# A change to a kernel

A Trainium2 kernel in raw Bass. Each change is traced through the code before it is run; then its result is given, and at the end why.

## The inputs

From the reference program:

~~~python
kernel_name = 'mk_xattn_ffn_d2_seqx_r4_6a32d1'
~~~

The reference program's inputs, by name, type and shape:

~~~text
x: float32 [2, 1024, 256]
ctx_1024: float32 [2, 154, 256]
fside_BxSxS2_0: float32 [2, 1024, 154]
mask_BxSxS2_ik0: int32 [2, 1024, 154]
L0_xattn_wq: float32 [256, 256]
L0_xattn_bq: float32 [256]
L0_xattn_wk: float32 [256, 256]
L0_xattn_bk: float32 [256]
L0_xattn_wv: float32 [256, 256]
L0_xattn_bv: float32 [256]
L0_xattn_wo: float32 [256, 256]
L0_xattn_bo: float32 [256]
L0_ffn_gate_w: float32 [8, 256]
L0_ffn_wg: float32 [8, 1024, 256]
L0_ffn_wu: float32 [8, 1024, 256]
L0_ffn_wd: float32 [8, 256, 1024]
L1_xattn_Wq: float32 [256, 256]
L1_xattn_bq: float32 [256]
L1_xattn_Wk: float32 [256, 256]
L1_xattn_bk: float32 [256]
L1_xattn_Wv: float32 [256, 256]
L1_xattn_bv: float32 [256]
L1_xattn_beta_risk: float32 []
L1_xattn_beta_prio: float32 []
L1_xattn_beta_impl: float32 []
L1_ffn_Wg: float32 [8, 256]
L1_ffn_W1: float32 [8, 256, 1024]
L1_ffn_W2: float32 [8, 512, 256]
~~~

## The kernel

This version passes the check below. Parts that the changes do not touch are left out, as marked.

~~~python
from contextlib import ExitStack
import concourse.bass as bass
from concourse import mybir
ALU = mybir.AluOpType
ACT = mybir.ActivationFunctionType
AX = mybir.AxisListType.X
F32, F16, BF16 = mybir.dt.float32, mybir.dt.float16, mybir.dt.bfloat16
I32, U32 = mybir.dt.int32, mybir.dt.uint32
P = 128
D = 256
KC = D // P
H = 16
DK = D // H
B = 2
E = 8
TOP = 2
N = 2048
NT = N // P
GT = 4
NG = NT // GT
GW = GT * P
SK = 154
KM = P
KR = SK - KM
QW = 32
VW = 2 * DK + 1
PENALTY = -1e30
BLK = 256
REGION = N + BLK
MAXBLK = N * TOP // BLK + E
AHEAD = MAXBLK + 2
TB_ROW, TB_PAD = 16, 48
TB_PACKED = 64
PACK = 32
CH = 1024
# ... lines 36 to 41 stand in the diff
    def __call__(self, ins):
        self.n += 1
        ins.then_inc(self.sem, 1)
    def settle(self):
        self.eng.wait_ge(self.sem, self.n)
def two_layers(nc, a, out):
    with ExitStack() as ctx:
        def sb(name, shape, dt=F32):
            return ctx.enter_context(nc.sbuf_tensor(name, shape, dt))
        sems = {}
        def S(name):
            if name not in sems:
                sems[name] = ctx.enter_context(nc.semaphore(name))
            return sems[name]
# ... lines 56 to 65 stand in the diff
        keys = sb("keys", [P, B * 2 * H * SK], F16)
        expo = sb("expo", [P, 2 * 4 * GW], F16)
        queries = sb("queries", [P, 2 * KC * GW], F16)
# ... lines 69 to 71 left out
        def part(arena, at, shape, dt=F32, rows=P):
            size = 1
            for n in shape[1:]:
                size *= n
            width = size * (1 if dt in (F16, BF16) else 2)
            v = arena[0:rows, at:at + width]
            if dt != F16:
                v = v.bitcast(dt)
            if len(shape) > 2:
                names = "abcdef"[:len(shape) - 1]
                v = v.rearrange("p (" + " ".join(names) + ") -> p " + " ".join(names), **dict(zip(names[1:], shape[2:])))
            return v, at + width
# ... lines 84 to 90 left out
        iota = sb("iota", [P, AHEAD])
        iota8 = iota[:, 0:8]
        head_of = sb("head_of", [P, 8], F16)
        quad_of = sb("quad_of", [P, 4], F16)
# ... lines 95 to 101 stand in the diff
        slot0 = sb("slot0", [P, 2, WS], F16)
        early = slot0[:, 0, :]
        ctxT, at = part(early, 0, [P, B, KC, SK])
        ctxR, at = part(early, at, [P, B, KC, 4, QW])
# ... lines 106 to 115 left out
        qs0, at = part(slot0[:, 1, :], 0, [P, 8 * GW], F16)
        v_tmp, at = part(slot0[:, 1, :], at, [P, D])
        v_hl, at = part(slot0[:, 1, :], at, [P, 2, D], F16)
# ... lines 119 to 125 left out
        mask_raw, at = part(inbox, 0, [P, GT, SK], I32)
        maskT_raw, at = part(inbox, at, [P, GW], I32)
        maskR_raw, at = part(inbox, at, [QW, GW], I32, rows=QW)
        penalties = sb("penalties", [P, NT * SK], F16)
# ... lines 130 to 138 left out
        ctx1, at = part(heads, 0, [P, B, KC, SK])
        folded, at = part(heads, at, [P, B, KC, SK])
        bq_rep, at = part(heads, at, [P, KC, P])
        v1r, _ = part(heads, at, [QW, B, D], rows=QW)
        v1m, at = part(turned_masks, 0, [P, B, D])
# ... lines 144 to 153 left out
        xTr, at = part(qs1, 0, [P, KC, GW])
        for n in ("Wk", "Wv"):
            w_sb[n], at = part(qs1, at, [P, KC, D])
        q_hi, at = part(queries, 0, [P, KC, GW], F16)
        q_lo, at = part(queries, at, [P, KC, GW], F16)
# ... lines 159 to 161 left out
        p_hi, at = part(probs, 0, [P, 20, GW], F16)
        p_lo, _ = part(probs, at, [P, 20, GW], F16)
        o_lo, at = part(heads, 0, [P, 2, 8, DK])
        o_sum, at = part(heads, at, [P, 2, 8, DK])
        o_n, at = part(heads, at, [P, GT, D])
        rden = sb("rden", [P, 2, 8])
        oT, at = part(heads, at, [P, 2, D])
        att, at = part(expo, 0, [P, 2, GT, SK])
        k1T, _ = part(expo, at, [P, B, KC, SK])
        pT, at = part(queries, 0, [P, GW])
        pTr, at = part(queries, at, [QW, GW], rows=QW)
# ... lines 173 to 175 left out
        passed, at = part(queries, 0, [1, AHEAD, E], rows=1)
        skipped, at = part(queries, at, [1, E], rows=1)
        row_of, at = part(queries, at, [1, AHEAD], rows=1)
# ... lines 179 to 186 stand in the diff
        dv = sb("dv", [P, GT])
        ev = sb("ev", [P, GT])
        dn = sb("dn", [P, GT])
# ... lines 190 to 193 left out
        ohp = sb("ohp", [P, NT, TOP, E])
        posk = sb("posk", [P, GT, TOP])
        drop = sb("drop", [P, GT, TOP])
# ... lines 197 to 206 stand in the diff
        over = sb("over", [P, E, 7])
        nblk = sb("nblk", [P, E])
        lem = sb("lem", [P, E, E])
        blk_end = sb("blk_end", [P, E])
        table = [sb("table0", [1, 96], I32), sb("table1", [1, 96], I32)]
        stage, _ = part(inbox, 0, [P, STAGES, CH])
        slot1, at = part(probs, 0, [P, 2, WS], F16)
        w_hl = [slot0, slot1]
# ... lines 215 to 221 stand in the diff
        class Layer:
            pass
        L = [Layer(), Layer()]
        for n, l in enumerate(L):
# ... lines 226 to 235 stand in the diff
            l.up_col = lambda kc, c, n=n: ((2048, 512)[n] + kc * 1024 + c * P)
            l.down_at = (4096, 2048)[n]
            l.beside = (([0], [1], [2], [3], [4, 5]), ([0], [1, 2], []))[n]
# ... lines 239 to 243 left out
        L[0].chunks = [(a[w], 1024 * i, 2048 * n + 1024 * i) for n, w in enumerate(("wg", "wu", "wd")) for i in range(2)]
        L[1].chunks = [(a["W1"], 0, 0), (a["W1"], 1024, 1024), (a["W2"], 0, 2048)]
        def wait_counted(eng, sem, value):
            eng.wait_ge(sem, value)
            eng.sem_inc(S("counted"), 1)
        block = ctx.enter_context(nc.Block())
        @block.sync
        def _(sp):
# ... lines 252 to 256 left out
            sp.dma_start(x[:, 0:GT, :], a["x"][0:GW, :].rearrange("(t p) d -> p t d", p=P)).then_inc(S("ld_x0"), 16)
            sp.dma_start(w_sb["wq"][:, :, :], a["wq"].rearrange("(k p) n -> p k n", p=P)).then_inc(S("ld_wq"), 16)
            def load_masks(g):
                b, q0 = g // 2, (g % 2) * GW
                sp.dma_start(mask_raw[:, :, :], a["mask"][g * GW:(g + 1) * GW, :].rearrange("(t p) s -> p t s", p=P)).then_inc(S("ld_mask"), 16)
                sp.dma_start(maskT_raw[:, :], a["maskT"][b, 0:KM, q0:q0 + GW]).then_inc(S("ld_mask"), 16)
                sp.dma_start(maskR_raw[0:KR, :], a["maskT"][b, KM:SK, q0:q0 + GW]).then_inc(S("ld_mask"), 16)
            load_masks(0)
            sp.dma_start(x[:, GT:2 * GT, :], a["x"][GW:2 * GW, :].rearrange("(t p) d -> p t d", p=P)).then_inc(S("ld_x1"), 16)
            sp.dma_start(w_sb["wv"][:, :, :], a["wv"].rearrange("(k p) n -> p k n", p=P)).then_inc(S("ld_v"), 16)
            sp.dma_start(brow["bv"][:, :], a["bv"].unsqueeze(0).broadcast_to([P, D])).then_inc(S("ld_v"), 16)
            def stack_keys(b):
# ... lines 269 to 274 left out
                for row, i in enumerate((0, 1, 0)):
                    for half in range(2):
                        to = slice(64 * half + DK * row, 64 * half + DK * (row + 1))
# ... lines 278 to 300 left out
            for g in (2, 3):
                sp.dma_start(x[:, g * GT:(g + 1) * GT, :],
                             a["x"][g * GW:(g + 1) * GW, :].rearrange("(t p) d -> p t d", p=P)).then_inc(S(f"ld_x{g}"), 16)
# ... lines 304 to 310 left out
            sp.dma_start(bo_f[:, :], a["bo"].unsqueeze(0).broadcast_to([P, D])).then_inc(S("ld_bo"), 16)
            stack_keys(1)
            sp.wait_ge(S("mask_used"), 3 * 3)
# ... lines 314 to 324 stand in the diff
                total = sp.value_load(table[l.n][0:1, 8:9], min_val=1, max_val=MAXBLK)
                wait_counted(sp, S(l.r + "_added"), total + 1)
            def fetch(l, e, n):
                src, col, _ = l.chunks[n]
                k = len(l.chunks)
                if isinstance(e, int):
                    if e * k + n >= STAGES:
                        sp.wait_ge(S(f"w_ready{l.n}"), e * k + n - STAGES + 1)
                    w = src[e]
                else:
                    sp.wait_ge(S(f"w_ready{l.n}"), e * k + n - STAGES + 1)
                    w = src[bass.ds(e, 1), :, :].rearrange("e p n -> (e p) n")
                sp.dma_start(stage[:, n % STAGES, :], w[:, col:col + CH]).then_inc(S(f"staged_{n}"), 16)
            def clear_padding(l):
                def clear(e, signal):
                    row = sp.value_load(table[l.n][0:1, bass.ds(e + TB_PAD, 1)], min_val=0, max_val=E * REGION - BLK)
                    sp.dma_start(rows[bass.ds(row, BLK), :].rearrange("(p s) d -> p (s d)", p=P),
                                 zeros[:, :].bitcast(F16)).then_inc(S(signal), 16)
                sp.wait_ge(S(l.r + "_table"), 1)
                clear(0, l.r + "_padded_first")
                with sp.Fori(1, E) as e:
                    clear(e, l.r + "_padded")
# ... lines 347 to 368 left out
            sp.dma_start(brow["Bv"][:, :], a["Bv"].unsqueeze(0).broadcast_to([P, D])).then_inc(S("ld_kv1"), 16)
            for n in range(STAGES, k0):
                fetch(L[0], 1, n)
            with sp.Fori(2, E) as e:
# ... lines 373 to 379 stand in the diff
                    added(L[0])
                    for g in range(NG):
                        sp.dma_start(x[:, g * GT:(g + 1) * GT, :],
                                     attended[g * GW:(g + 1) * GW, :].rearrange("(t p) d -> p t d", p=P)).then_inc(S(f"ld_x{g}"), 16)
            for g in range(NG):
# ... lines 385 to 391 stand in the diff
            added(L[1])
        @block.gpsimd
        def _(pool):
# ... lines 395 to 398 left out
            ch(pool.affine_select(out=ident[:, :], in_=ident[:, :], compare_op=ALU.not_equal, fill=1.0, base=0,
                                  pattern=[[-1, P]], channel_multiplier=1))
            ch(pool.affine_select(out=earlier[:, :], in_=identb[:, :], compare_op=ALU.is_gt, fill=0.0, base=0,
                                  pattern=[[1, P]], channel_multiplier=-1))
# ... lines 403 to 408 left out
            ch(pool.tensor_copy(iota[:, :], iota_i[:, :]))
            ch.settle()
            ch(pool.tensor_scalar(thr[:, :], iota8[:, 1:8], float(BLK), None, ALU.mult))
# ... lines 412 to 420 stand in the diff
            pool.memset(k_rest[:, :, :, :].rearrange("p b r k -> p (b r k)").bitcast(F32), 0.0).then_inc(S("k_blank"), 1)
# ... lines 422 to 424 left out
            def spread_bias():
# ... lines 426 to 439 left out
                pool.tensor_tensor(bo3[:, :], bo_r[:, :], bo_p[2][:, :], ALU.add).then_inc(S("bo_set"), 1)
            for g in range(NG):
                pool.wait_ge(S("ld_mask"), 48 * (g + 1))
# ... lines 443 to 449 stand in the diff
                if g < 2:
                    pool.memset((qs0, qs1)[g][:, :].bitcast(F32), 0.0).then_inc(S("q_blank"), 1)
            def low_parts(l, e, slot, chunks):
                k = len(l.chunks)
# ... lines 454 to 467 stand in the diff
                    for hf in range(2):
                        pool.indirect_dma_start(
                            out=l.sums, out_offset=bass.IndirectOffsetOnAxis(ap=row_to[:, hf:hf + 1], axis=0),
                            in_=yb[:, hf, :], in_offset=None, bounds_check=N - 1, oob_is_err=False,
                            compute_op=ALU.add).then_inc(S(r + "_stored"), 16)
                    pool.wait_ge(S(r + "_stored"), g * 32 + 32)
                    pool.sem_inc(S(r + "_added"), 1)
            def scale_phi():
                pool.wait_ge(S("ld_phi"), 64)
                ch(pool.tensor_tensor(betas[:, 3:4], betas[:, 0:1], betas[:, 1:2], ALU.add))
                ch.settle()
                ch(pool.tensor_tensor(betas[:, 3:4], betas[:, 3:4], betas[:, 2:3], ALU.subtract))
                ch.settle()
                pool.tensor_scalar(phi[:, :, :], phi[:, :, :], betas[:, 3:4], None, ALU.mult).then_inc(S("phi_set"), 1)
# ... lines 482 to 496 stand in the diff
                pool.wait_ge(S(r + "_slot"), g + 1)
                for t in range(GT):
# ... lines 499 to 523 stand in the diff
                    ch.settle()
                    ins = pool.tensor_tensor(to[:, t, D:2 * D], xln[:, t, :], to[:, t, 0:D], ALU.subtract)
                    if t < GT - 1:
                        ch(ins)
                ins.then_inc(S(r + "_xp"), 1)
            spread_bias()
            for g in range(NG):
                split_rows(L[0], g)
# ... lines 532 to 557 stand in the diff
            def mm(o, l, r, start, stop, **kw):
# ... lines 559 to 769 left out
            def experts(l):
                r, tb, pairs = l.r, table[l.n], l.pairs
                def turn_block(g):
                    pe.wait_ge(S(r + "_xraw"), g * 16 + 16)
# ... lines 774 to 778 left out
                def one_block(g, wh, wl, width):
                    pe.wait_ge(S(r + "_xbT"), g + 1)
                    for j in range(pairs):
                        pe.wait_ge(S(r + "_h32"), g * pairs + j + 1)
# ... lines 783 to 793 left out
                    for c in range(l.hc):
                        if c % 2 == 0:
                            pe.wait_ge(S(r + "_h"), g * pairs + c // 2 + 3)
                        at = l.down_at + c * D
                        for hf in range(width // P):
# ... lines 799 to 801 left out
                            last = mm(o, h_lo[:, c, tk], wh[:, at:at + D], False, c == l.hc - 1)
                    last.then_inc(S(r + "_down"), 1)
                pe.sem_inc(S(r + "_xbT_ps"), 1)
# ... lines 805 to 816 stand in the diff
                            with pe.If(g + half < end):
                                one_block(g, wh, wl, BLK)
# ... lines 819 to 849 left out
            def score_tokens(n):
                turn_tokens(n)
                g = turns[n][1]
                if g:
                    pe.wait_ge(S("a1_att"), g)
# ... lines 855 to 867 left out
            def weigh_tokens(g):
                pe.wait_ge(S("a1_pT"), 2 * (g + 1))
# ... lines 870 to 875 stand in the diff
                    last = mm(o, pTr[0:KR, t * P:(t + 1) * P], v1r[0:KR, g // 2, :], False, True)
# ... lines 877 to 887 left out
            for g in range(NG):
# ... lines 889 to 892 left out
                    route_tokens(3)
# ... lines 894 to 900 stand in the diff
                    route_positions(L[1], g - 1)
# ... lines 902 to 905 left out
        def _(act):
            def x_evac(c, g, dst, bank=0):
                act.wait_ge(S(c + "_xT_ps"), g + 1)
                act.copy(dst[:, :, :], ps[:, bank:bank + 2, :]).then_inc(S(c + "_xT"), 1)
# ... lines 910 to 915 left out
            def gates(l, g):
                act.wait_ge(S(l.r + "_d"), g + 1)
                act.activation(ev[:, :], dv[:, :], ACT.Exp).then_inc(S(l.r + "_e"), 1)
# ... lines 919 to 925 stand in the diff
                    n = g * GT + t
                    ins = act.activation(xln[:, t, :], x[:, n, :], ACT.Identity, bias=nb[c][:, n:n + 1], scale=ry[c][:, n:n + 1])
                    if c != "a0" or t == GT - 1:
                        ins.then_inc(S(c + "_ln"), 1)
# ... lines 930 to 933 left out
            def rows_turned(g, tiles, bank, turned):
                cols = slice(tiles.start * P, tiles.stop * P)
                act.wait_ge(S("r0_xT_ps"), turned)
                act.copy(xT[:, :, cols], ps[:, bank:bank + 2, cols]).then_inc(S("r0_xT"), 1)
            def out_turned(g, j):
# ... lines 939 to 941 left out
                act.copy(oT[:, :, :], ps[:, out_bank(g), :]).then_inc(S("a0_oT"), 1)
            def low_outputs(g, t):
# ... lines 944 to 950 left out
                act.copy(o_lo[:, :, :, :], ps[:, at:at + 2, 0:8 * VW].rearrange("p b (h v) -> p b h v", v=VW)[:, :, :, DK + 1:VW]).then_inc(S("a0_olo"), 1)
            def maxima_turned(g):
                act.wait_ge(S("a0_mT_ps"), g + 1)
                act.copy(edge[QW:QW + 2 * H, g, :], psb[QW:QW + 2 * H, 2, 0:GW]).then_inc(S("a0_mT"), 1)
# ... lines 955 to 1017 left out
            def experts(l):
                r, pairs = l.r, l.pairs
                act.sem_inc(S(r + "_y"), 1)
                act.sem_inc(S(r + "_added"), 1)
                act.wait_ge(S(r + "_table"), 1)
                tb = table[l.n]
# ... lines 1024 to 1034 stand in the diff
                            for n in l.beside[step]:
                                high_part(l, *coming, n)
                    for j in range(pairs + 1):
# ... lines 1038 to 1041 left out
                            act.activation(s_act[:, j % 2, :], ps[:, 2 * (j % 2), :], l.act).then_inc(S(r + "_s"), 1)
                        if j:
# ... lines 1044 to 1055 stand in the diff
                                             scale=carried[:, bass.ds(g, 1), hf, 0:1].rearrange("p b d -> p (b d)"))
                    ins.then_inc(S(r + "_y"), 1)
                    split(pairs)
                def blocks_of(e, coming=None):
                    first = act.value_load(tb[0:1, bass.ds(e, 1)], min_val=0, max_val=MAXBLK - 1)
                    end = act.value_load(tb[0:1, bass.ds(e + 1, 1)], min_val=1, max_val=MAXBLK)
                    if coming:
                        one_block(first, coming)
                        with act.If(end - first - 1):
                            with act.Fori(first + 1, end) as g:
                                one_block(g)
                    else:
                        with act.Fori(first, end) as g:
                            one_block(g)
                act.wait_ge(S(r + "_padded_first"), 16)
                for n in range(2):
                    act.wait_ge(S(f"{r}_scattered{n}"), 16 * NT * TOP // 2)
# ... lines 1073 to 1084 stand in the diff
            act.wait_ge(S("kv_ps"), 4)
            act.wait_ge(S("ld_kv1"), 7 * 16)
# ... lines 1087 to 1092 left out
            def tokens_turned(n):
# ... lines 1094 to 1097 left out
                act.copy((xT if c == "a1" else xTr)[:, :, :], ps[:, 0:2, :]).then_inc(S("t1_out"), 1)
# ... lines 1099 to 1103 left out
            def weights_turned(g):
# ... lines 1105 to 1107 left out
                act.copy(pT[:, :], ps[:, 4, :]).then_inc(S("a1_pT"), 1)
                act.copy(pTr[0:KR, :], ps[0:KR, 5, :]).then_inc(S("a1_pT"), 1)
# ... lines 1110 to 1112 left out
                normalise("r1", g, g + 1)
            tokens_turned(0)
# ... lines 1115 to 1124 stand in the diff
            tokens_turned(5)
            gates(L[1], 0)
# ... lines 1127 to 1139 left out
        def _(dve):
# ... lines 1141 to 1182 left out
            for b in range(B):
                for kc in range(KC):
                    ins = dve.tensor_copy(ctxR[:, b, kc, :, 0:KR], ctxT[:, b, kc, KM:SK].unsqueeze(1).broadcast_to([P, 4, KR]))
# ... lines 1186 to 1192 left out
            for t in range(2):
                ins = dve.tensor_scalar(xln[:, t, :], x[:, t, :], mv["a0"][:, t, 0:1], ry["a0"][:, t:t + 1], ALU.subtract, ALU.mult)
# ... lines 1195 to 1197 left out
            def key_parts(b):
                for oc in range(KC):
# ... lines 1200 to 1202 left out
                    ins = dve.scalar_tensor_tensor(kt[:, oc, 1, :], kp, bk, kt[:, oc, 0, :], ALU.add, ALU.subtract)
# ... lines 1204 to 1206 left out
            def key_blocks(b, oc):
                hs = slice(8 * oc, 8 * oc + 8)
                ins = dve.tensor_tensor(k_blk[:, b, hs, :], k_parts[b][:, oc, 0, :].unsqueeze(1).broadcast_to([P, 8, SK]),
# ... lines 1210 to 1214 left out
            def value_parts(b, rem):
                vh = v_tmp[:, :].rearrange("p (h d) -> p h d", d=DK)
                to = v_rem[:, b].rearrange("p q a v -> p (q a) v") if rem else v_ext[:, b]
# ... lines 1218 to 1227 left out
                ins = dve.tensor_tensor(to[:, :, DK + 1:VW], vh, to[:, :, 0:DK], ALU.subtract)
# ... lines 1229 to 1245 left out
            def folded_keys():
# ... lines 1247 to 1249 left out
                for b in range(B):
                    ch(dve.tensor_tensor(v1m[:, b, :], ps[:, 2, b * D:(b + 1) * D], brow["Bv"][:, :], ALU.add))
                    ins = dve.tensor_tensor(v1r[0:KR, b, :], ps[0:KR, 3, b * D:(b + 1) * D], brow["Bv"][0:KR, :], ALU.add)
# ... lines 1253 to 1263 left out
                for b in range(B):
                    tb = slice(b * NT // B, (b + 1) * NT // B)
# ... lines 1266 to 1290 left out
                    dve.tensor_reduce(mx[:, t, h0:h0 + 6].rearrange("p (b h) -> p b h", b=2), v, AX, ALU.max).then_inc(S("a0_mx"), 1)
                else:
                    ch(dve.tensor_reduce(mx[:, t, h0:h0 + 3], ps[:, at, 0:3 * SK].rearrange("p (h s) -> p h s", s=SK), AX, ALU.max))
                    dve.tensor_reduce(mx[:, t, h0 + 3:h0 + 4], ps[:, at + 1, 0:SK].unsqueeze(1), AX, ALU.max).then_inc(S("a0_mx"), 1)
# ... lines 1295 to 1308 left out
            def choose(l, g):
                r = l.r
                tg = slice(g * GT, (g + 1) * GT)
# ... lines 1312 to 1319 left out
                ins = dve.tensor_tensor(dv[:, :], mx8[:, :, 1], mx8[:, :, 0], ALU.subtract)
                ch(ins)
                ch.settle()
                ins = dve.tensor_tensor(dv[:, :], dv[:, :], ry[r][:, tg], ALU.mult)
                ins.then_inc(S(r + "_d"), 1)
# ... lines 1325 to 1335 left out
                dve.tensor_tensor(cumb[:, g + 1, :], cumb[:, g, :], gsum[:, :], ALU.add).then_inc(S(r + "_sel"), 1)
            def place(l, g):
                r = l.r
                tg = slice(g * GT, (g + 1) * GT)
                dve.wait_ge(S(r + "_pos_ps"), g + 1)
                pos = l.pos(g).rearrange("p (t e) -> p t e", e=E)
                ch(dve.tensor_tensor(ohp[:, tg, :, :], oh[:, tg, :, :], pos.unsqueeze(2).broadcast_to([P, GT, TOP, E]), ALU.mult))
                ch.settle()
                ch(dve.tensor_reduce(posk[:, :, :], ohp[:, tg, :, :], AX, ALU.add))
# ... lines 1345 to 1363 stand in the diff
                dve.wait_ge(S(r + "_cnt_ps"), 1)
                ch(dve.tensor_scalar(cnt[:, :], l.pos(NG - 1)[:, 0:E], float(l.cap), None, ALU.min))
# ... lines 1366 to 1373 left out
                ch(dve.tensor_tensor(lem[:, :, :], le[:, :, :], nblk[:, :].unsqueeze(1).broadcast_to([P, E, E]), ALU.mult))
# ... lines 1375 to 1380 stand in the diff
                                     be.unsqueeze(1).broadcast_to([1, AHEAD, E]), ALU.is_ge))
                ch(dve.tensor_scalar(skipped[:, :], nblk[0:1, :], float(-BLK), float(REGION), ALU.mult, ALU.add))
# ... lines 1383 to 1393 left out
                ch(dve.scalar_tensor_tensor(row_of[:, :], iota[0:1, :], float(BLK), row_of[:, :], ALU.mult, ALU.add))
# ... lines 1395 to 1400 stand in the diff
            negate(0)
            q_low(1)
            for g in range(NG):
# ... lines 1404 to 1406 left out
                for u in range(20):
                    dve.wait_ge(S("a0_phi"), 20 * g + u + 1)
                    dve.tensor_tensor(p_lo[:, u, :], e_ring[:, u % 4, :], p_hi[:, u, :], ALU.subtract).then_inc(S("a0_plo"), 1)
# ... lines 1410 to 1420 left out
                    if g == 0 and u == 19:
                        dve.wait_ge(S("kv_ps"), 3)
                        dve.tensor_tensor(gate[:, :, :, :], gate[:, :, :, :],
                                          ps[:, 6, 0:2 * E].rearrange("p (n e) -> p n e", n=2).unsqueeze(2).broadcast_to([P, 2, KC, E]),
                                          ALU.subtract).then_inc(S("kv_done"), 1)
# ... lines 1426 to 1454 left out
            def experts(l):
                r, pairs = l.r, l.pairs
# ... lines 1457 to 1459 left out
                dve.sem_inc(S(r + "_h32"), 2)
# ... lines 1461 to 1466 stand in the diff
                        n = g * pairs + j
                        if j < pairs:
# ... lines 1469 to 1471 left out
                            dve.tensor_tensor(h32[:, j % 2, :], s_act[:, j % 2, :], ps[:, 2 * (j % 2) + 1, :], ALU.mult).then_inc(S(r + "_h32"), 1)
                        if j:
# ... lines 1474 to 1476 left out
                            dve.tensor_tensor(h_lo[:, 2 * j - 2:2 * j, :].rearrange("p c t -> p (c t)"), h32[:, (j - 1) % 2, :],
                                              h_hi[:, 2 * j - 2:2 * j, :].rearrange("p c t -> p (c t)"), ALU.subtract).then_inc(S(r + "_h"), 1)
# ... lines 1479 to 1486 left out
            def logits(g):
# ... lines 1488 to 1491 left out
                for t in range(GT):
                    n = g * GT + t
                    ins = dve.scalar_tensor_tensor(att[:, g % 2, t, :], ps[:, 2 + t // 2, (t % 2) * SK:(t % 2 + 1) * SK], ry["a1"][:, n:n + 1],
# ... lines 1495 to 1497 left out
                ins.then_inc(S("a1_att"), 1)
                ch.settle()
                dve.wait_ge(S("a1_att"), g + 1)
                ch(dve.tensor_reduce(mx1[:, g % 2, :], att[:, g % 2, :, :], AX, ALU.max))
                ch.settle()
                dve.tensor_scalar(mx1[:, g % 2, :], mx1[:, g % 2, :], -1.0, None, ALU.mult).then_inc(S("a1_nm"), 1)
            def attended_rows(g):
# ... lines 1505 to 1508 left out
                for t in range(GT):
                    n = g * GT + t
                    dve.scalar_tensor_tensor(x[:, n, :], ps[:, 6 + t // 2, (t % 2) * D:(t % 2 + 1) * D], rd1[:, t:t + 1], x[:, n, :],
                                             ALU.mult, ALU.add).then_inc(S("a1_x"), 1)
# ... lines 1513 to 1526 left out
            root_of("r1", 1, 1)
            choose(L[1], 0)
            take_logits(L[1], 1)
            logits(3)
            attended_rows(2)
            root_of("r1", 2, 1)
            place(L[1], 0)
            choose(L[1], 1)
            take_logits(L[1], 2)
            place(L[1], 1)
            attended_rows(3)
# ... lines 1538 to 1583 left out
~~~

## The check

Each version is built for the chip and then run in the instruction-level simulator with its race detector on. The run must end, and the outputs must be finite and agree with the reference within bounds. A version can fail by a data race, a semaphore race, a deadlock, NaN or inf, wrong values, a read of memory that it has not written, or a refusal by the build. The simulator fills memory that was never written with NaN and refuses most reads of bytes that still belong to an earlier tile.

## Change 1, to the kernel above

~~~diff
--- before.py
+++ after.py
@@ -36,6 +36,8 @@
 STAGES = 3
 FAR = 1 << 20
 EPS = 1e-5
+RW = 2 * D + 8
+TOKEN, SECOND, GAIN, FIRST = range(D, D + 4)
 class Chain:
     def __init__(self, eng, sem):
         self.eng, self.sem, self.n = eng, sem, 0
@@ -56,10 +58,9 @@
         ps = ctx.enter_context(nc.psum_tensor("ps", [P, 8, 512], F32))
         psh = ps[:, :, :].bitcast(F16)
         psb = ps[:, :, :].bitcast(BF16)
-        rows = nc.dram_tensor("rows", (E * REGION, 2 * D), F16, kind="Internal").ap()
+        rows = nc.dram_tensor("rows", (E * REGION, RW), F16, kind="Internal").ap()
         q_out = nc.dram_tensor("q_out", (NG, 2, D, GW), F16, kind="Internal").ap()
         k_out = nc.dram_tensor("k_out", (B, 2, D, SK), F16, kind="Internal").ap()
-        meta = [nc.dram_tensor(f"meta{n}", (E * REGION, 2), F32, kind="Internal").ap() for n in range(2)]
         attended = nc.dram_tensor("attended", (N, D), F32, kind="Internal").ap()
         WS = 6144
         probs = sb("probs", [P, 2 * 20 * GW], F16)
@@ -95,7 +96,7 @@
         m16 = sb("m16", [P, H], BF16)
         msel = sb("msel", [P, H, P], BF16)
         mselr = sb("mselr", [P, H, QW], BF16)
-        zeros = sb("zeros", [P, 512])
+        zeros = sb("zeros", [P, RW])
         thr = sb("thr", [P, 7])
         le = sb("le", [P, 8, 8])
         x = sb("x", [P, NT, D])
@@ -179,8 +180,8 @@
         in_use, at = part(queries, at, [1, AHEAD], rows=1)
         first_block, at = part(queries, at, [1, E], rows=1)
         room, at = part(queries, at, [1, E], rows=1)
-        xp = sb("xp", [P, GT, 2 * D], F16)
-        xps = [xp, part(penalties, 0, [P, GT, 2 * D], F16)[0]]
+        xps = [sb("xp", [P, GT, RW], F16), part(penalties, 0, [P, GT, RW], F16)[0]]
+        beside_row = [o[:, :, :].bitcast(F32) for o in xps]
         lg = sb("lg", [P, GT, E])
         mx8 = sb("mx8", [P, GT, 8])
         ix8 = sb("ix8", [P, GT, 8], U32)
@@ -197,10 +198,10 @@
         slotf = sb("slotf", [P, NT, TOP])
         idxf = sb("idxf", [P, NT, TOP])
         oh = sb("oh", [P, NT, TOP, E])
-        sent = sb("sent", [P, NT, TOP, 2])
-        weight, token = sent[:, :, :, 0], sent[:, :, :, 1].bitcast(I32)
-        nowhere = sb("nowhere", [P, 16, 2])
         carried = sb("carried", [P, AHEAD, 2, 2])
+        share = sb("share", [P, 2])
+        expert_of = sb("expert_of", [P, AHEAD])
+        blk_passed = sb("blk_passed", [P, AHEAD, E], BF16)
         row_to = sb("row_to", [P, 2], I32)
         slot_s = sb("slot_s", [P, NT, TOP], I32)
         cnt = sb("cnt", [P, E])
@@ -215,7 +216,7 @@
         h_hi, at = part(probs, at, [P, 8, BLK], F16)
         h_lo, at = part(probs, at, [P, 8, BLK], F16)
         s_act, at = part(probs, at, [P, 2, 2 * BLK])
-        x_raw, at = part(probs, at, [P, 2, 2 * D], F16)
+        x_raw, at = part(probs, at, [P, 2, RW], F16)
         h32, keys_at = part(keys, keys_at, [P, 2, 2 * BLK])
         xbT, keys_at = part(keys, keys_at, [P, 2, KC, BLK], F16)
         yb, keys_at = part(keys, keys_at, [P, 2, D])
@@ -226,10 +227,13 @@
             l.n, l.r = n, f"r{n}"
             l.I = (1024, 512)[n]
             l.lg = lambda g, n=n: ps[:, 6, 0:GT * E] if n else ps[:, 6 if g == NG - 1 else 0, 0:GT * E]
-            l.pos = lambda g, n=n: ps[:, 3, 320:320 + GT * E] if n else ps[:, 3 if g < 2 else 1, 0:GT * E]
+            l.pos = lambda g, n=n: ps[:, 7, 0:GT * E] if n else ps[:, 3 if g < 2 else 1, 0:GT * E]
             l.hc = l.I // P
             l.pairs = l.hc // 2
-            l.meta, l.sums = meta[n], (attended, out)[n]
+            l.sums = (attended, out)[n]
+            l.slots = (2, 4)[n]
+            l.early = l.slots - 1
+            l.w = (lambda slot: w_hl[slot], lambda slot: w_hl[slot // 2][:, :, slot % 2 * WS // 2:][:, :, 0:WS // 2])[n]
             l.cap = (N, N * TOP * 5 // 4 // E)[n]
             l.act = (ACT.Silu, ACT.Gelu)[n]
             l.gate_col = lambda kc, c, n=n: (kc * 1024 + c * P)
@@ -314,11 +318,7 @@
             load_masks(3)
             for n in range(3):
                 sp.dma_start(betas[:, n:n + 1], a["betas"][n].unsqueeze(0).broadcast_to([P, 1])).then_inc(S("ld_phi"), 16)
-            sp.wait_ge(S("nowhere_set"), 1)
             sp.wait_ge(S("zeros_set"), 1)
-            for l in L:
-                sp.dma_start(l.meta.rearrange("(p b s) d -> p b (s d)", p=P, s=16),
-                             nowhere[:, :, :].rearrange("p s d -> p (s d)").unsqueeze(1).broadcast_to([P, E * REGION // (P * 16), 32])).then_inc(S("meta_blank"), 16)
             def keep_rows(l, g, signal):
                 sp.dma_start(l.sums[g * GW:(g + 1) * GW, :].rearrange("(t p) d -> p t d", p=P), x[:, g * GT:(g + 1) * GT, :]).then_inc(S(signal), 16)
             def added(l):
@@ -373,7 +373,7 @@
                 for n in range(k0):
                     fetch(L[0], e, n)
             sp.wait_ge(S("w_ready0"), E * k0)
-            for e in range(2):
+            for e in range(L[1].early + 1):
                 for n in range(len(L[1].chunks)):
                     fetch(L[1], e, n)
                 if e == 0:
@@ -385,7 +385,7 @@
                 sp.wait_ge(S("a1_x"), GT * (g + 1))
                 keep_rows(L[1], g, "r1_kept")
             clear_padding(L[1])
-            with sp.Fori(2, E) as e:
+            with sp.Fori(L[1].early + 1, E) as e:
                 for n in range(len(L[1].chunks)):
                     fetch(L[1], e, n)
             sp.wait_ge(S("r1_kept"), 16 * NG)
@@ -412,9 +412,6 @@
             ch(pool.memset(cumb[:, 0, :], 0.0))
             pool.memset(ctxR[:, :, :, :, :], 0.0).then_inc(S("v_blanks"), 1)
             ch(pool.memset(mean[:, :], 1.0 / D))
-            ch(pool.memset(nowhere[:, :, 0], 0.0))
-            pool.memset(nowhere[:, :, 1].bitcast(I32), FAR).then_inc(S("nowhere_set"), 1)
-            pool.iota(token, pattern=[[P, NT], [0, TOP]], base=0, channel_multiplier=1).then_inc(S("tokens"), 1)
             ch.settle()
             pool.memset(edge[:, :, :].rearrange("p g t -> p (g t)").bitcast(F32), 0.0).then_inc(S("consts"), 1)
             pool.memset(k_main[:, :, :, :].rearrange("p b h k -> p (b h k)").bitcast(F32), 0.0).then_inc(S("k_blank"), 1)
@@ -443,7 +440,9 @@
                 if g == 0:
                     pool.wait_ge(S("consts"), 2)
                 if g == 1:
-                    pool.memset(zeros[:, :], 0.0).then_inc(S("zeros_set"), 1)
+                    ch(pool.memset(zeros[:, :], 0.0))
+                    ch.settle()
+                    pool.memset(zeros[:, :].rearrange("p (s d) -> p s d", s=2)[:, :, TOKEN].bitcast(I32), FAR).then_inc(S("zeros_set"), 1)
                 pool.tensor_scalar(pen[:, g * GT:(g + 1) * GT, :], mask_raw[:, :, :], 0.0, PENALTY, ALU.is_equal, ALU.mult).then_inc(S("mask_used"), 1)
                 pool.tensor_scalar(penT[:, g, :], maskT_raw[:, :], 0.0, PENALTY, ALU.is_equal, ALU.mult).then_inc(S("mask_used"), 1)
                 pool.tensor_scalar(edge[0:KR, g, :], maskR_raw[0:KR, :], 0.0, PENALTY, ALU.is_equal, ALU.mult).then_inc(S("mask_used"), 1)
@@ -454,14 +453,15 @@
                 for n in chunks:
                     at = l.chunks[n][2]
                     pool.wait_ge(S(f"w_hi{l.n}"), e * k + n + 1)
-                    pool.tensor_tensor(w_hl[slot][:, 1, at:at + CH], stage[:, n % STAGES, :], w_hl[slot][:, 0, at:at + CH],
+                    w = l.w(slot)
+                    pool.tensor_tensor(w[:, 1, at:at + CH], stage[:, n % STAGES, :], w[:, 0, at:at + CH],
                                        ALU.subtract).then_inc(S(f"w_ready{l.n}"), 1)
             def add_results(l, e):
                 tb, r = table[l.n], l.r
                 first = pool.value_load(tb[0:1, bass.ds(e, 1)], min_val=0, max_val=MAXBLK - 1)
                 end = pool.value_load(tb[0:1, bass.ds(e + 1, 1)], min_val=1, max_val=MAXBLK)
                 with pool.Fori(first, end) as g:
-                    wait_counted(pool, S(r + "_carried"), g * 16 + 16)
+                    wait_counted(pool, S(r + "_carried"), g + 1)
                     pool.tensor_copy(row_to[:, :], carried[:, bass.ds(g, 1), :, 1].bitcast(I32).rearrange("p b h -> p (b h)")).then_inc(S(r + "_to"), 1)
                     wait_counted(pool, S(r + "_to"), g + 1)
                     wait_counted(pool, S(r + "_y"), g + 2)
@@ -482,15 +482,16 @@
             def rest_of_experts(l):
                 pool.wait_ge(S(l.r + "_kept"), 16 * NG)
                 pool.wait_ge(S(l.r + "_table"), 1)
-                low_parts(l, 1, 1, range(len(l.chunks)))
-                add_results(l, 0)
-                with pool.Fori(0, E // 2 - 1) as pr:
-                    for slot in range(2):
-                        low_parts(l, pr * 2 + slot + 2, slot, range(len(l.chunks)))
-                        add_results(l, pr * 2 + slot + 1)
-                if l.n == 0:
-                    scale_phi()
-                add_results(l, E - 1)
+                n, slots = range(len(l.chunks)), l.slots
+                with pool.Fori(0, E // slots - 1) as pr:
+                    for slot in range(slots):
+                        low_parts(l, pr * slots + slot + l.early, (slot + l.early) % slots, n)
+                        add_results(l, pr * slots + slot)
+                low_parts(l, E - 1, (E - 1) % slots, n)
+                for e in range(E - slots, E):
+                    if l.n == 0 and e == E - 1:
+                        scale_phi()
+                    add_results(l, e)
             def scatter(l, g):
                 r = l.r
                 pool.wait_ge(S(r + "_xp"), g + 1)
@@ -499,25 +500,13 @@
                     for k in range(TOP):
                         pool.indirect_dma_start(
                             out=rows, out_offset=bass.IndirectOffsetOnAxis(ap=slot_s[:, g * GT + t, k:k + 1], axis=0),
-                            in_=xps[g % 2 if l.n else 0][:, t, :], in_offset=None, bounds_check=E * REGION - 1,
+                            in_=xps[g % 2][:, t, :], in_offset=None, bounds_check=E * REGION - 1,
                             oob_is_err=False).then_inc(S(f"{r}_scattered{g % 2}"), 16)
-            def scatter_weights(l, g):
-                r = l.r
-                if g == 0:
-                    pool.wait_ge(S("meta_blank"), 32)
-                    pool.wait_ge(S("tokens"), 1)
-                for t in range(GT):
-                    for k in range(TOP):
-                        pool.indirect_dma_start(
-                            out=l.meta, out_offset=bass.IndirectOffsetOnAxis(ap=slot_s[:, g * GT + t, k:k + 1], axis=0),
-                            in_=sent[:, g * GT + t, k, :], in_offset=None, bounds_check=E * REGION - 1,
-                            oob_is_err=False).then_inc(S(f"{r}_meta"), 16)
             def split_rows(l, g):
-                r, to = l.r, xps[g % 2 if l.n else 0]
-                if l.n and g >= 2:
-                    pool.wait_ge(S(f"r1_scattered{g % 2}"), 16 * GT * TOP * (g // 2))
-                if l.n == 0 and g:
-                    pool.wait_ge(S(f"r0_scattered{(g - 1) % 2}"), 16 * GT * TOP * ((g + 1) // 2))
+                r, to = l.r, xps[g % 2]
+                if g >= 2:
+                    pool.wait_ge(S(f"{r}_scattered{g % 2}"), 16 * GT * TOP * (g // 2))
+                ch(pool.iota(beside_row[g % 2][:, :, TOKEN].bitcast(I32), pattern=[[P, GT]], base=g * GW, channel_multiplier=1))
                 for t in range(GT):
                     pool.wait_ge(S(r + "_ln"), GT * g + t + 1)
                     ch(pool.tensor_copy(to[:, t, 0:D], xln[:, t, :]))
@@ -532,26 +521,20 @@
                 if g == 1:
                     low_parts(L[0], 0, 0, range(0, STAGES))
                 scatter(L[0], g)
-                if g < 2:
-                    scatter_weights(L[0], g)
                 if g == 1:
                     low_parts(L[0], 0, 0, range(STAGES, 2 * STAGES))
-            scatter_weights(L[0], 2)
-            scatter_weights(L[0], 3)
             rest_of_experts(L[0])
             low_parts(L[1], 0, 0, range(len(L[1].chunks)))
+            for e in range(1, L[1].early):
+                low_parts(L[1], e, e, range(len(L[1].chunks)))
             split_rows(L[1], 0)
             split_rows(L[1], 1)
             scatter(L[1], 0)
-            scatter_weights(L[1], 0)
             split_rows(L[1], 2)
             scatter(L[1], 1)
-            scatter_weights(L[1], 1)
             split_rows(L[1], 3)
             scatter(L[1], 2)
             scatter(L[1], 3)
-            scatter_weights(L[1], 2)
-            scatter_weights(L[1], 3)
             rest_of_experts(L[1])
         @block.tensor
         def _(pe):
@@ -805,12 +788,12 @@
                 pe.sem_inc(S(r + "_down"), 1)
                 pe.wait_ge(S(r + "_table"), 1)
                 turn_block(0)
-                with pe.Fori(0, E // 2) as pr:
-                    for slot in range(2):
-                        packed = pe.value_load(tb[0:1, bass.ds(pr * 2 + slot + TB_PACKED, 1)], min_val=0, max_val=PACK * 2 * PACK)
+                with pe.Fori(0, E // l.slots) as pr:
+                    for slot in range(l.slots):
+                        packed = pe.value_load(tb[0:1, bass.ds(pr * l.slots + slot + TB_PACKED, 1)], min_val=0, max_val=PACK * 2 * PACK)
                         first, end, half = packed // (2 * PACK), packed // 2 % PACK, packed % 2
-                        wait_counted(pe, S(f"w_ready{l.n}"), (pr * 2 + slot + 1) * len(l.chunks))
-                        wh, wl = w_hl[slot][:, 0, :], w_hl[slot][:, 1, :]
+                        wait_counted(pe, S(f"w_ready{l.n}"), (pr * l.slots + slot + 1) * len(l.chunks))
+                        wh, wl = l.w(slot)[:, 0, :], l.w(slot)[:, 1, :]
                         with pe.Fori(first, end) as g:
                             with pe.If(g + half >= end):
                                 one_block(g, wh, wl, P)
@@ -870,6 +853,8 @@
                 if g:
                     pe.wait_ge(S("a1_x"), GT * g)
                     pe.wait_ge(S("r1_lg"), g)
+                if g >= 2:
+                    pe.wait_ge(S("r1_slot"), g - 1)
                 for t in range(GT):
                     o = ps[:, 6 + t // 2, (t % 2) * D:(t % 2 + 1) * D]
                     mm(o, pT[:, t * P:(t + 1) * P], v1m[:, g // 2, :], True, False)
@@ -894,7 +879,6 @@
                 elif g == 1:
                     score_tokens(4)
                     route_tokens(5)
-                    pe.wait_ge(S("a1_att"), NG)
                     route_positions(L[1], 0)
                 else:
                     route_tokens(4 + g)
@@ -919,7 +903,7 @@
             def high_part(l, e, slot, n):
                 at = l.chunks[n][2]
                 act.wait_ge(S(f"staged_{n}"), (e + 1 + l.n * E) * 16)
-                act.copy(w_hl[slot][:, 0, at:at + CH], stage[:, n % STAGES, :]).then_inc(S(f"w_hi{l.n}"), 1)
+                act.copy(l.w(slot)[:, 0, at:at + CH], stage[:, n % STAGES, :]).then_inc(S(f"w_hi{l.n}"), 1)
             def normalise(c, g, done, tiles=range(GT)):
                 act.wait_ge(S(c + "_nb"), done)
                 for t in tiles:
@@ -1024,11 +1008,6 @@
                 def load(g):
                     row = act.value_load(tb[0:1, bass.ds(g + TB_ROW, 1)], min_val=0, max_val=E * REGION - BLK)
                     act.dma_start(x_raw[:, :, :], rows[bass.ds(row, BLK), :].rearrange("(h p) d -> p h d", p=P)).then_inc(S(r + "_xraw"), 16)
-                def load_carried(g):
-                    row = act.value_load(tb[0:1, bass.ds(g + TB_ROW, 1)], min_val=0, max_val=E * REGION - BLK)
-                    act.wait_ge(S(r + "_meta"), 16 * NT * TOP)
-                    act.dma_start(carried[:, bass.ds(g, 1), :, :].rearrange("p b h d -> p (b h) d"),
-                                  l.meta[bass.ds(row, BLK), :].rearrange("(h p) d -> p h d", p=P)).then_inc(S(r + "_carried"), 16)
                 def one_block(g, coming=None):
                     def split(step):
                         if coming:
@@ -1044,12 +1023,10 @@
                             act.wait_ge(S(r + "_h32"), n + 2)
                             act.copy(h_hi[:, 2 * j - 2:2 * j, :].rearrange("p c t -> p (c t)"), h32[:, (j - 1) % 2, :]).then_inc(S(r + "_hh"), 1)
                             split(j - 1)
-                        if j == pairs // 2:
-                            load_carried(g)
                     act.wait_ge(S(r + "_xbT_ps"), g + 3)
+                    act.wait_ge(S(r + "_carried"), g + 2)
                     load(g + 2)
                     act.wait_ge(S(r + "_down"), g + 2)
-                    act.wait_ge(S(r + "_carried"), g * 16 + 16)
                     wait_counted(act, S(r + "_added"), g + 1)
                     for hf in range(2):
                         ins = act.activation(yb[:, hf, :], ps[:, 4 + hf, 0:D], ACT.Identity,
@@ -1073,12 +1050,14 @@
                 load(0)
                 act.wait_ge(S(r + "_padded"), 16 * (E - 1))
                 act.wait_ge(S(r + "_xbT_ps"), 2)
+                act.wait_ge(S(r + "_carried"), 1)
                 load(1)
-                with act.Fori(0, E // 2 - 1) as pr:
-                    blocks_of(pr * 2, (pr * 2 + 1, 1))
-                    blocks_of(pr * 2 + 1, (pr * 2 + 2, 0))
-                blocks_of(E - 2, (E - 1, 1))
-                blocks_of(E - 1)
+                with act.Fori(0, E // l.slots - 1) as pr:
+                    for slot in range(l.slots):
+                        blocks_of(pr * l.slots + slot, (pr * l.slots + slot + l.early, (slot + l.early) % l.slots))
+                blocks_of(E - l.slots, (E - 1, (E - 1) % l.slots))
+                for e in range(E - l.slots + 1, E):
+                    blocks_of(e)
                 total = act.value_load(tb[0:1, 8:9], min_val=1, max_val=MAXBLK)
                 wait_counted(act, S(r + "_xraw"), total * 16 + 32)
             experts(L[0])
@@ -1115,10 +1094,14 @@
             tokens_turned(1)
             exponentials(0)
             weights_turned(0)
+            for n in range(len(L[1].chunks)):
+                high_part(L[1], 1, 1, n)
             tokens_turned(2)
             exponentials(1)
             tokens_turned(3)
             weights_turned(1)
+            for n in range(len(L[1].chunks)):
+                high_part(L[1], 2, 2, n)
             tokens_turned(4)
             tokens_normalised(0)
             exponentials(2)
@@ -1345,19 +1328,21 @@
                 dve.wait_ge(S(r + "_e"), g + 1)
                 ch(dve.tensor_scalar(dn[:, :], ev[:, :], 1.0, None, ALU.add))
                 ch.settle()
-                dve.wait_ge(S("tokens"), 1)
-                ch(dve.reciprocal(weight[:, tg, 0], dn[:, :]))
+                if g >= 2:
+                    dve.wait_ge(S(f"{r}_scattered{g % 2}"), 16 * GT * TOP * (g // 2))
+                beside = beside_row[g % 2]
+                ch(dve.reciprocal(dn[:, :], dn[:, :]))
+                ch(dve.tensor_copy(beside[:, :, FIRST], idxf[:, tg, 0]))
                 to = slot_s[:, tg, :] if l.n == 0 else slotf[:, tg, :]
                 if l.n:
                     ch(dve.tensor_scalar(drop[:, :, :], posk[:, :, :], float(l.cap), None, ALU.is_ge))
-                ins = dve.scalar_tensor_tensor(to, idxf[:, tg, :], float(REGION), posk[:, :, :], ALU.mult, ALU.add)
-                ch(ins)
-                ch.settle()
-                ins = dve.tensor_tensor(weight[:, tg, 1], weight[:, tg, 0], ev[:, :], ALU.mult)
+                ch(dve.scalar_tensor_tensor(to, idxf[:, tg, :], float(REGION), posk[:, :, :], ALU.mult, ALU.add))
+                ch.settle()
+                ch(dve.tensor_tensor(beside[:, :, SECOND], dn[:, :], ev[:, :], ALU.mult))
                 if l.n:
-                    ch(ins)
-                    ins = dve.scalar_tensor_tensor(slot_s[:, tg, :], drop[:, :, :], float(FAR), slotf[:, tg, :], ALU.mult, ALU.add)
-                ins.then_inc(S(r + "_slot"), 1)
+                    ch(dve.scalar_tensor_tensor(slot_s[:, tg, :], drop[:, :, :], float(FAR), slotf[:, tg, :], ALU.mult, ALU.add))
+                ch.settle()
+                dve.tensor_tensor(beside[:, :, GAIN], dn[:, :], beside[:, :, SECOND], ALU.subtract).then_inc(S(r + "_slot"), 1)
             def count(l):
                 r, tb = l.r, table[l.n]
                 ch(dve.memset(tb[:, :], 0))
@@ -1375,6 +1360,8 @@
                 ch.settle()
                 ch(dve.tensor_reduce(blk_end[:, :], lem[:, :, :], AX, ALU.add))
                 ch.settle()
+                ch(dve.tensor_tensor(blk_passed[:, :, :], iota[:, :].unsqueeze(2).broadcast_to([P, AHEAD, E]),
+                                     blk_end[:, :].unsqueeze(1).broadcast_to([P, AHEAD, E]), ALU.is_ge))
                 be = blk_end[0:1, :]
                 ch(dve.tensor_copy(tb[0:1, 1:9], be))
                 ch(dve.tensor_tensor(passed[:, :, :], iota[0:1, :].unsqueeze(2).broadcast_to([1, AHEAD, E]),
@@ -1395,6 +1382,7 @@
                 ch.settle()
                 ch(dve.scalar_tensor_tensor(tb[0:1, TB_PACKED:TB_PACKED + E], first_block[:, :], 2.0, room[:, :], ALU.mult, ALU.add))
                 dve.tensor_tensor(tb[0:1, TB_ROW:TB_ROW + AHEAD], row_of[:, :], in_use[:, :], ALU.mult).then_inc(S(r + "_table"), 1)
+                dve.tensor_reduce(expert_of[:, :], blk_passed[:, :, :], AX, ALU.add).then_inc(S(r + "_share"), 1)
             q_low(0)
             for n in range(12):
                 maximum(0, n)
@@ -1461,6 +1449,14 @@
                 def turned(g):
                     dve.wait_ge(S(r + "_xbT_ps"), g + 2)
                     dve.tensor_copy(xbT[:, :, :, :].rearrange("p a b c -> p (a b c)"), psh[:, 6, :]).then_inc(S(r + "_xbT"), 1)
+                    own = carried[:, bass.ds(g, 1), :, :].rearrange("p b h d -> p (b h) d")
+                    wait_counted(dve, S(r + "_share"), g + 1)
+                    dve.scalar_tensor_tensor(share[:, :], raw[:, :, FIRST], expert_of[:, bass.ds(g, 1)], raw[:, :, GAIN], ALU.is_equal,
+                                             ALU.mult).then_inc(S(r + "_share"), 1)
+                    dve.tensor_copy(own[:, :, 1].bitcast(I32), raw[:, :, TOKEN].bitcast(I32))
+                    wait_counted(dve, S(r + "_share"), g + 2)
+                    dve.tensor_tensor(own[:, :, 0], share[:, :], raw[:, :, SECOND], ALU.add).then_inc(S(r + "_carried"), 1)
+                raw = x_raw[:, :, :].bitcast(F32)
                 turned(0)
                 with dve.Fori(0, total) as g:
                     for j in range(pairs + 1):
~~~

### Trace

1. The diff, hunk by hunk.
 - Constants: `RW` = 520 fp16; TOKEN, SECOND, GAIN, FIRST = fp32 columns 256 to 259.
 - `rows` widens; the DRAM `meta` tensors go.
 - `zeros` becomes [P, 520] fp32.
 - `xps` and the fp32 view `beside_row`; `xps[1]` lies in `penalties`.
 - `sent`, `nowhere` go; `share`, `expert_of`, `blk_passed` arrive.
 - `x_raw` widens inside `probs`.
 - Layer 1 `pos` moves from bank 3 to bank 7; `l.slots`, `l.early`, `l.w`.
 - SP: meta blanking goes; layer 1 fetch bounds become 4.
 - Pool: constants, zeros with FAR, `l.w`, `_carried` counts, `rest_of_experts`, scatter, iota in `split_rows`, call order.
 - PE: expert slots, a new `r1_slot` wait in `weigh_tokens`, removal of an `a1_att` wait before `route_positions(L[1], 0)`.
 - ACT: `l.w`, `load_carried` removed, `_carried` waits, slot loop, two early `high_part` groups.
 - DVE: `place`, `count`, `turned`.

2. Sizes. A row is 520 fp16 = 260 fp32, so column 259 is the last. `zeros` gives 1040 fp16 per partition, which equals 256 rows × 520 / 128 partitions; its view with s=2 puts TOKEN at 256 of each 260. `xps[1]` takes 4 × 520 = 2080 of `penalties`' 16 × 154 = 2464. In `probs`: slot1 12288, h_hi to 14336, h_lo to 16384, s_act to 18432, x_raw to 19472, below 20480. These fit.

3. Row contents. In `place`, dn becomes 1/(1+e); SECOND = dn·e; after a settle GAIN = dn − SECOND; FIRST = first expert. In `turned`, (FIRST == expert)·GAIN + SECOND gives dn for the first expert and dn·e for the second. Padding rows carry weight 0 and token FAR, which `bounds_check=N - 1` drops. `expert_of` counts the `blk_end` values that do not exceed the block number, hence the expert; its output is fp32. The arithmetic is right.

4. `_share` and `_carried`. `count` raises `_share` to 1; `turned(0)` waits 1, raises to 2, waits 2; `turned(1)` waits 2. `turned(0)` leaves `_carried` 1, and `load(1)` waits for 1. In block 0 ACT waits `S(r + "_carried"), g + 2` = 2 before `load(2)` overwrites the `x_raw` half-use that `turned(1)` reads. Pool waits g + 1. The last `turned(total)` has index at most 24, under AHEAD = 26. Could ACT read `carried[g]` early? No, the wait for g + 2 precedes the activation.

5. Correction of a phrase in step 4: `load` writes all of `x_raw`, not a half; the wait still covers every read of `turned(g+1)`, since the increment sits on the last reading instruction and the VectorE queue is strict FIFO by the Trainium skill's PSUM page.

6. Expert slots. Layer 0: slots 2, early 1; Pool does low 1..6 with add 0..5, then low 7, add 6, `scale_phi`, add 7, as before. Layer 1: slots 4, early 3; the one trip does low 3..6 into slots 3,0,1,2 with add 0..3, then low 7 into slot 3, add 4..7. ACT matches: blocks 0..3 bring 3..6, block 4 brings 7, then 5, 6, 7. `slot % 2 * WS // 2` is 0 or 3072, and chunks end at 3072. Slot 0 is rewritten for expert 4 during expert 1, after ACT waited `_down` for expert 0.

7. SP fetches of layer 1. Fetch e=3 waits `w_ready1` ≥ 7 to 9, hence `low_parts(L[1], 2, ...)`, hence `high_part(L[1], 2, 2, n)`, which ACT does after `weights_turned(1)`. Does that need anything SP sends later? The x loads are issued at e == 0, before it, and `keep_rows` comes after. No cycle is visible here.

8. `xps[1]` in layer 0. Before, layer 0 used only `xps[0]`. Now `split_rows(L[0], 1)` puts its iota into `penalties` before the `r0_ln` wait, ordered only behind `scatter(L[0], 0)`, thus behind `r0_slot` ≥ 1. Bytes for tiles 0 to 13 are covered, so two tiles of group 3 are among them. Could attention of layer 0 still need those penalties? The reads of `pen` and the place of `place(L[0], 0)` in the DVE loop are left out, so this stays a possible race and is not settled.

9. PSUM bank 7. Layer 1 positions now share bank 7 with `o = ps[:, 6 + t // 2, ...]` for t = 2, 3 of `weigh_tokens`. `route_positions(L[1], 0)` follows `choose(L[1], 0)`, whose printed place is after `root_of("r1", 1, 1)`, which needs group 1's attended rows; the earlier bank 7 reads are then done. In the other direction, `weigh_tokens(2)` must not overwrite positions of group 0 before `place(L[1], 0)` reads them. The new wait handles that:
`if g >= 2: pe.wait_ge(S("r1_slot"), g - 1)`.

10. Is that wait reachable? For g = 2 it needs `r1_slot` ≥ 1. The only printed increment is the last line of `place`: `.then_inc(S(r + "_slot"), 1)`, so `place(L[1], 0)` must finish. The DVE tail, which no hunk touches, reads in order: `choose(L[1], 0)`, `take_logits(L[1], 1)`, `logits(3)`, `attended_rows(2)`, `root_of("r1", 2, 1)`, `place(L[1], 0)`. So `place(L[1], 0)` stands behind `attended_rows(2)` on one in-order queue.

11. What does `attended_rows(2)` need? It reads `ps[:, 6 + t // 2, ...]` for group 2, the output of `weigh_tokens(2)`. Its wait line is among the left-out lines 1505 to 1508, but the data exist only once `weigh_tokens(2)` has run. Could it be that `r1_slot` gets a starting value elsewhere? `scatter` waits `S(r + "_slot"), g + 1` for group g, so one count per `place` is its meaning; an initial increment would let group 0 scatter too soon.

12. The values at that point: PE stands in `weigh_tokens(2)` with a1_x ≥ 8 and r1_lg ≥ 2 satisfied, since `take_logits(L[1], 1)` precedes, and waits for r1_slot 1 with the semaphore at 0. DVE stands in `attended_rows(2)` waiting for PE. Pool's `scatter(L[1], 0)` waits for r1_slot too. Neither PE nor DVE can proceed. For g = 3 the wait is r1_slot ≥ 2, and `place(L[1], 1)` does precede `attended_rows(3)`; only group 2 closes the cycle.

13. `place` itself with g ≥ 2 waits `scattered{g % 2}` ≥ 128. For layer 0, `place(L[0], 2)` needs `scatter(L[0], 0)`, which needs only slot 1 and xp 1. That one closes without a cycle.

14. Ranking. The wait cycle between `weigh_tokens(2)` and `attended_rows(2)` before `place(L[1], 0)` follows on every schedule from printed lines. The `penalties` reuse in layer 0 would come earlier in time but rests on unseen lines, so it ranks as possible only. The forecast is a hang in the second layer's attention: PE waits for `r1_slot`, DVE waits for PE.

Verdict before the run: it deadlocks (chance of passing: 5 in 100).

### Result

The version produced NaN or inf.

~~~text
NonfiniteError: xp has 16 nan elements, 0.02403846153846154%
~~~

## Trying a fix

The message counts 16 NaNs in `xp`; its percentage gives 66560 = 128 × 520 elements, one row tile read as F16. `place` puts fp32 `SECOND` and `GAIN` there, and `scatter` reads them through F16 `xps`, where a low half can spell a NaN. The widened F16 row set this off. A repair can move rows as F32: finite fp16 pairs never spell an fp32 NaN, so the check stays active. The same slip is in `load`.

Steps 10 to 12 found a further cycle; `place(L[1], 0)` must precede `attended_rows(2)`. Step 8's aliasing is likely live, and layer 1's early iota also enters `penalties` before `r1_ln`. Restoring layer 0's single buffer and letting Pool copy the side fields in `scatter` avoids both and removes DVE's scatter waits.

~~~diff
--- before.py
+++ after.py
@@ -59,5 +59,5 @@
         psh = ps[:, :, :].bitcast(F16)
         psb = ps[:, :, :].bitcast(BF16)
-        rows = nc.dram_tensor("rows", (E * REGION, RW), F16, kind="Internal").ap()
+        rows = nc.dram_tensor("rows", (E * REGION, RW // 2), F32, kind="Internal").ap()
         q_out = nc.dram_tensor("q_out", (NG, 2, D, GW), F16, kind="Internal").ap()
         k_out = nc.dram_tensor("k_out", (B, 2, D, SK), F16, kind="Internal").ap()
@@ -201,4 +201,5 @@
         carried = sb("carried", [P, AHEAD, 2, 2])
         share = sb("share", [P, 2])
+        sides = sb("sides", [P, NT, 3])
         expert_of = sb("expert_of", [P, AHEAD])
         blk_passed = sb("blk_passed", [P, AHEAD, E], BF16)
@@ -340,5 +341,5 @@
                     row = sp.value_load(table[l.n][0:1, bass.ds(e + TB_PAD, 1)], min_val=0, max_val=E * REGION - BLK)
                     sp.dma_start(rows[bass.ds(row, BLK), :].rearrange("(p s) d -> p (s d)", p=P),
-                                 zeros[:, :].bitcast(F16)).then_inc(S(signal), 16)
+                                 zeros[:, :]).then_inc(S(signal), 16)
                 sp.wait_ge(S(l.r + "_table"), 1)
                 clear(0, l.r + "_padded_first")
@@ -497,15 +498,20 @@
                 pool.wait_ge(S(r + "_xp"), g + 1)
                 pool.wait_ge(S(r + "_slot"), g + 1)
+                side = beside_row[g % 2 if l.n else 0]
+                ch(pool.iota(side[:, :, TOKEN].bitcast(I32), pattern=[[P, GT]], base=g * GW, channel_multiplier=1))
+                ch(pool.tensor_copy(side[:, :, SECOND:FIRST + 1], sides[:, g * GT:(g + 1) * GT, :]))
+                ch.settle()
                 for t in range(GT):
                     for k in range(TOP):
                         pool.indirect_dma_start(
                             out=rows, out_offset=bass.IndirectOffsetOnAxis(ap=slot_s[:, g * GT + t, k:k + 1], axis=0),
-                            in_=xps[g % 2][:, t, :], in_offset=None, bounds_check=E * REGION - 1,
+                            in_=side[:, t, :], in_offset=None, bounds_check=E * REGION - 1,
                             oob_is_err=False).then_inc(S(f"{r}_scattered{g % 2}"), 16)
             def split_rows(l, g):
-                r, to = l.r, xps[g % 2]
-                if g >= 2:
-                    pool.wait_ge(S(f"{r}_scattered{g % 2}"), 16 * GT * TOP * (g // 2))
-                ch(pool.iota(beside_row[g % 2][:, :, TOKEN].bitcast(I32), pattern=[[P, GT]], base=g * GW, channel_multiplier=1))
+                r, to = l.r, xps[g % 2 if l.n else 0]
+                if l.n and g >= 2:
+                    pool.wait_ge(S(f"r1_scattered{g % 2}"), 16 * GT * TOP * (g // 2))
+                if l.n == 0 and g:
+                    pool.wait_ge(S(f"r0_scattered{(g - 1) % 2}"), 16 * GT * TOP * ((g + 1) // 2))
                 for t in range(GT):
                     pool.wait_ge(S(r + "_ln"), GT * g + t + 1)
@@ -1008,5 +1014,5 @@
                 def load(g):
                     row = act.value_load(tb[0:1, bass.ds(g + TB_ROW, 1)], min_val=0, max_val=E * REGION - BLK)
-                    act.dma_start(x_raw[:, :, :], rows[bass.ds(row, BLK), :].rearrange("(h p) d -> p h d", p=P)).then_inc(S(r + "_xraw"), 16)
+                    act.dma_start(x_raw[:, :, :].bitcast(F32), rows[bass.ds(row, BLK), :].rearrange("(h p) d -> p h d", p=P)).then_inc(S(r + "_xraw"), 16)
                 def one_block(g, coming=None):
                     def split(step):
@@ -1329,9 +1335,6 @@
                 ch(dve.tensor_scalar(dn[:, :], ev[:, :], 1.0, None, ALU.add))
                 ch.settle()
-                if g >= 2:
-                    dve.wait_ge(S(f"{r}_scattered{g % 2}"), 16 * GT * TOP * (g // 2))
-                beside = beside_row[g % 2]
                 ch(dve.reciprocal(dn[:, :], dn[:, :]))
-                ch(dve.tensor_copy(beside[:, :, FIRST], idxf[:, tg, 0]))
+                ch(dve.tensor_copy(sides[:, tg, FIRST - SECOND], idxf[:, tg, 0]))
                 to = slot_s[:, tg, :] if l.n == 0 else slotf[:, tg, :]
                 if l.n:
@@ -1339,9 +1342,9 @@
                 ch(dve.scalar_tensor_tensor(to, idxf[:, tg, :], float(REGION), posk[:, :, :], ALU.mult, ALU.add))
                 ch.settle()
-                ch(dve.tensor_tensor(beside[:, :, SECOND], dn[:, :], ev[:, :], ALU.mult))
+                ch(dve.tensor_tensor(sides[:, tg, 0], dn[:, :], ev[:, :], ALU.mult))
                 if l.n:
                     ch(dve.scalar_tensor_tensor(slot_s[:, tg, :], drop[:, :, :], float(FAR), slotf[:, tg, :], ALU.mult, ALU.add))
                 ch.settle()
-                dve.tensor_tensor(beside[:, :, GAIN], dn[:, :], beside[:, :, SECOND], ALU.subtract).then_inc(S(r + "_slot"), 1)
+                dve.tensor_tensor(sides[:, tg, GAIN - SECOND], dn[:, :], sides[:, tg, 0], ALU.subtract).then_inc(S(r + "_slot"), 1)
             def count(l):
                 r, tb = l.r, table[l.n]
@@ -1525,7 +1528,7 @@
             take_logits(L[1], 1)
             logits(3)
+            place(L[1], 0)
             attended_rows(2)
             root_of("r1", 2, 1)
-            place(L[1], 0)
             choose(L[1], 1)
             take_logits(L[1], 2)
~~~

Every row transfer now has an F32 view, so packed low halves are not judged as fp16. `place(L[1], 0)` gets its positions from work PE issues before `weigh_tokens(2)`, which should open the cycle. `sides` costs 192 bytes per partition, which the SBUF total may or may not allow. Remaining risks are the left-out waits around bank 7, `l.w` slots over live arenas during layer 1 attention, and the early high and low weight parts. Chance of passing: 57 in 100.

The patched version passed the check.

The run confirms the patched version as a whole, not on a chip. The `F32` views move the same bytes and quiet the finiteness check. The earlier `place(L[1], 0)` opens the cycle of steps 10 to 12, which no run reached. The call of `weigh_tokens(2)` is in left-out lines, so the try's claim that PE issues the positions before it is inferred; the pass is consistent with it. That `penalties` is "likely live" guesses at left-out lines; no run tested it alone. Its cure gives up the change's second buffer in layer 0 and adds Pool copies, perhaps more order than needed.

## Why change 1 failed

The checker tests finiteness at the operand's dtype; this comes from the message. About one in 32 arbitrary low halves has all five fp16 exponent bits set. That gives about 8 among the 256 low halves of SECOND and GAIN in one tile, and the reported 16 is of the same order. The exact elements are not printed. Before the change `xp` held only real fp16 values, and the weights travelled apart in the F32 tensor `sent`.

The Trainium skill's DMA page calls the default operation a memcpy and a cast one with differing dtypes. Both sides here were fp16, so a chip would move the same bytes; only the checker objects.

The trace in hindsight. Step 3 checked the values of SECOND and GAIN and step 2 only widths. Neither asked under which dtype `in_=xps[g % 2][:, t, :]` reads those words, although `beside_row` holds a `bitcast(F32)` of the same buffers and finiteness was part of the stated check.

Steps 9 to 12 found a wait cycle that the printed lines support. It lies in layer 1, later than layer 0's scatter, so the run did not reach it; the patched version moves `place(L[1], 0)` ahead of `attended_rows(2)` and lacks it. Step 14 ranked it first because it overlooked the earlier failure, so its forecast of a hang and the verdict of a deadlock were wrong for this run.

Step 8 rightly left its doubt over `penalties` open. The patched version keeps layer 0 out of `xps[1]`, so its pass does not show whether the failing version also had a race there.

To carry over. When a change packs fp32 or int32 words into an fp16 row, check the dtype under which every DMA reads that row, because this checker tests finiteness at that dtype even when the transfer only copies bytes.
